# A change to a kernel

A Trainium2 kernel in raw Bass. Each change is traced through the code before it is run; then its result is given, and at the end why.

## The inputs

From the reference program:

~~~python
kernel_name = 'mk_recurrent_d1_jaxref_r8_d7aa6b'
~~~

The reference program's inputs, by name, type and shape:

~~~text
L0_attn_x: float32 [16, 512, 128]
L0_attn_conv_w: float32 [128, 1, 4]
L0_attn_conv_b: float32 [128]
L0_attn_W_r: float32 [128, 128]
L0_attn_b_r: float32 [128]
L0_attn_W_i: float32 [128, 128]
L0_attn_b_i: float32 [128]
L0_attn_log_a: float32 [128]
L0_attn_W_out: float32 [128, 128]
L0_attn_gamma: float32 [128]
L0_ffn_wqkv: float32 [2, 128, 1536]
L0_ffn_q_scale: float32 [2, 64]
L0_ffn_k_scale: float32 [2, 64]
L0_ffn_wo: float32 [2, 512, 128]
L0_ffn_ln_g: float32 [2, 128]
L0_ffn_ln_b: float32 [2, 128]
L0_ffn_w1: float32 [2, 128, 682]
L0_ffn_b1: float32 [2, 682]
L0_ffn_w2: float32 [2, 341, 128]
L0_ffn_b2: float32 [2, 128]
~~~

## The kernel

This version passes the check below. Parts that the changes do not touch are left out, as marked.

~~~python
from contextlib import ExitStack
import numpy as np
import concourse.bass as bass
from concourse import mybir
F32 = mybir.dt.float32
BF16 = mybir.dt.bfloat16
F32R = mybir.dt.float32r
ALU = mybir.AluOpType
ACT = mybir.ActivationFunctionType
AX = mybir.AxisListType.X
NB, L, D = 16, 512, 128
TPB = L // 128
NT = NB * TPB
DEPTH, HEADS, DH, WIN = 2, 8, 64, 64
INNER = HEADS * DH
# ... lines 16 to 22 left out
def program(nc, d, out):
    ctx = ExitStack()
    with ctx:
        def sb(name, shape, dt=F32):
            return ctx.enter_context(nc.sbuf_tensor(name, shape, dt))
        def sem(name):
            return ctx.enter_context(nc.semaphore(name))
# ... lines 30 to 32 left out
        wqkv = sb("wqkv", [128, 2, 3 * INNER], F32R)
# ... lines 34 to 37 left out
        tabl = sb("tabl", [128, 2, TPB, 2, DH])
# ... lines 39 to 47 left out
        mv = sb("mv", [128, TPB, 2])
        rst = sb("rst", [128, TPB])
        nmr = sb("nmr", [128, TPB])
        ro = sb("ro", [128, NB, TPB])
# ... lines 52 to 57 left out
        oT = sb("oT", [128, 4, L])
        h2, sq, rsd = (sb(n_, [128, L]) for n_ in ("h2", "sq", "rsd"))
        hsh = sb("hsh", [128, 2, L])
        side = sb("side", [128, 3, L])
        hT = sb("hT", [128, 2, 2, L], F32R)
        ps = ctx.enter_context(nc.psum_tensor("ps", [128, 8, 512], F32))
        def sp_(name, shape, dt=F32):
            return phase.enter_context(nc.sbuf_tensor(name, shape, dt))
        with ExitStack() as phase:
            t1, t2, t3, sqk = (sp_(n_, [128, 1024]) for n_ in ("t1", "t2", "t3", "sqk"))
            P, PT = (sp_(n_, [128, 8, 128]) for n_ in ("P", "PT"))
            qT = sp_("qT", [128, 4, 128])
            kT = sp_("kT", [128, 4, 64 + 256])
            Vn, Vs = (sp_(n_, [128, TPB, INNER]) for n_ in ("Vn", "Vs"))
# ... lines 72 to 82 left out
        xr = [side[:, 0, :], side[:, 1, :]]
        xnb = side[:, 2, :]
        wk = [side[:, 0, :], side[:, 1, :]]
        wraw = B[:, 0:3 * INNER]
        qs0, qs1 = B[:, 2048:2304], oT[:, 2, 0:256]
        gl = [side[:, 0, :], side[:, 1, :], room[:, 0:L]]
        ti = [oT[:, 0, :], oT[:, 1, :]]
        cv = [oT[:, 3, :], side[:, 2, :]]
        xe = [oT[:, 0, :], oT[:, 1, :]]
        ge = [oT[:, 2, :], oT[:, 3, :]]
# ... lines 93 to 96 left out
        def seq(buf, b):
            return buf[:, b * L:(b + 1) * L]
        def tiles(buf):
# ... lines 100 to 107 stand in the diff
        HALF = (slice(0, 64), 0), (slice(64, 128), 1)
        s_xin = [sem("s_xin0"), sem("s_xin1")]
        s_idf, s_tab, s_qks, s_mask, s_wts, s_w1, s_w2, s_gam, s_wq1, s_hsh, s_h2, s_xa = (
            sem(n_) for n_ in ("s_idf", "s_tab", "s_qks", "s_mask", "s_wts", "s_w1", "s_w2", "s_gam", "s_wq1", "s_hsh", "s_h2", "s_xa"))
        s_wq0 = [sem(f"s_wq0{c}") for c in range(3)]
        s_vlo = [sem(f"s_vlo{t}") for t in range(TPB)]
        s_vhi = [sem(f"s_vhi{t}") for t in range(TPB)]
        s_out = [sem("s_out0"), sem("s_out1")]
        s_qkv, s_vm, s_sim, s_tpq, s_tpk, s_tpp, s_av = (
            sem(n_) for n_ in ("s_qkv", "s_vm", "s_sim", "s_tpq", "s_tpk", "s_tpp", "s_av"))
        s_wo, s_mu, s_va, s_tx, s_mmo, s_ug, s_ua, s_y, s_gr, s_gi, s_te, s_b1 = (
# ... lines 119 to 137 stand in the diff
            def ln_turn(b, bank):
                e.wait_ge(s_nrm, b + 1)
                for t in range(TPB):
                    k = e.transpose(ps[:, bank, t * 128:(t + 1) * 128], xnb[:, t * 128:(t + 1) * 128], idf[:])
                k.then_inc(s_tx, 1)
            def product(o, b, t, n):
                for j, (p, q) in enumerate(THREE):
                    k = mm(o, hT[:, b % 2, p, t * 128:(t + 1) * 128], wqkv[:, q, n * 512:(n + 1) * 512], j == 0, j == 2)
                return k
            def qk_proj(l, i):
                b, t = divmod(i, TPB)
                n = l * NT + i
                if t == 0:
                    e.wait_ge(s_h, l * NB + b + 1)
                if n:
                    e.wait_ge(s_t2, 2 * n)
# ... lines 154 to 163 stand in the diff
                e.wait_ge(s_kt, min(n + 2, l * NT + NT))
                for g in range(8):
                    if g % 4 == 0:
                        e.wait_ge(s_pn, 2 * n + g // 4 + 1)
                    k = e.transpose(ps[:, 5 + g // 4, (g % 4) * 128:(g % 4 + 1) * 128], P[:, g, :], idf[:])
                k.then_inc(s_tpp, 1)
            def turn_qk(l, i):
                n = l * NT + i
                c0 = tq[i % 2]
                e.wait_ge(s_tn, n + 1)
# ... lines 174 to 181 left out
            def sims(l, i):
                n, t = l * NT + i, i % TPB
# ... lines 184 to 189 left out
                for hh, (p, _) in enumerate(HALF):
                    for w in range(2):
                        mm(ps[64 * w:64 * w + 64, 3 + hh, :].rearrange("p (c k) -> p c k", c=4), idb[p, p],
                           mask[p, min(t + w, 1), :].unsqueeze(1).to_broadcast([64, 4, 128]), True, False)
                for c in range(4):
                    for hh, (p, _) in enumerate(HALF):
                        for w in range(2):
                            k0 = (t % 2) * 128 + w * 64
                            k = mm(ps[64 * w:64 * w + 64, 3 + hh, c * 128:(c + 1) * 128], qT[p, c, 64 * w:64 * w + 64],
# ... lines 199 to 201 left out
            def attend(l, i):
                n = l * NT + i
                b, t = divmod(i, TPB)
                m = l * NB + b
                e.wait_ge(s_PT, n + 1)
                e.wait_ge(s_vhi[t], 16 * (m + 1))
                if t:
# ... lines 209 to 231 stand in the diff
                for c in range(4):
                    k = mm(ps[:, bank, 0:256], wo[:, l, c, :], oT[:, c, u * 256:u * 256 + 256], c == 0, c == 3)
                k.then_inc(s_wo, 1)
            def mean(l, b, bank):
                e.wait_ge(s_h2, 32 * (l * NB + b + 1))
                mm(ps[:, bank, :], avg[:], h2[:]).then_inc(s_mu, 1)
            def var(l, b, bank):
                e.wait_ge(s_sqh, l * NB + b + 1)
                mm(ps[:, bank, :], avg[:], rsd[:]).then_inc(s_va, 1)
            def bias1(l):
                e.wait_ge(s_w1, 16 * (l + 1))
                e.wait_ge(s_t2, 2 * (l + 1) * NT)
                for h in range(2):
                    for j, (o, n) in enumerate(CH):
                        k = mm(ps[0:n, 1, 3 * h + j:3 * h + j + 1], w1[:, h * HID + o:h * HID + o + n], lcol(l, 1))
                k.then_inc(s_b1, 1)
            def rec_out(b, bank):
                e.wait_ge(s_hs, b + 1)
                a = seq(A, b)
                for t in range(TPB):
                    k = mm(ps[:, bank, t * 128:(t + 1) * 128], a[:, t * 128:(t + 1) * 128], wr[:, 2, :])
                k.then_inc(s_mmo, 1)
            def up(l, b):
                m = l * NB + b
                if b == 0:
                    e.wait_ge(s_wlo, 4 * (l + 1))
                e.wait_ge(s_hnlo, m + 1)
                def three(bank, o, n):
                    for c, (p, q) in enumerate(THREE):
                        k = mm(ps[0:n, bank, :], w1r[:, q, o:o + n], hnr[:, b % 2, p, :], c == 0, c == 2)
                    return k
                for j, (o, n) in enumerate(CH):
                    if b:
                        e.wait_ge(s_gl, 3 * (m - 1) + j + 1)
                    elif j < 2:
# ... lines 267 to 271 left out
                        e.wait_ge(s_hxf, 3 * (m - 1) + j + 1)
                    elif j == 0:
                        e.wait_ge(s_t2, 2 * (l + 1) * NT)
# ... lines 275 to 281 stand in the diff
                if b == 0:
                    e.wait_ge(s_w2, 16 * (l + 1))
                if b:
                    e.wait_ge(s_xf, m)
                for j, (o, n) in enumerate(CH):
                    e.wait_ge(s_hxf, 3 * m + j + 1)
                    k = mm(ps[:, 6, :], w2[0:n, j, :], hxf[0:n, b % 2, j, :], j == 0, j == 2)
                k.then_inc(s_y, 1)
            def gates(b):
                e.wait_ge(s_cv, 4 * (b + 1))
                if b == 0:
                    e.wait_ge(s_xadd, 2 * NB)
                elif b == 1:
                    e.wait_ge(s_hc, NB)
                elif b == 2:
                    e.wait_ge(s_rv, NB)
                else:
                    e.wait_ge(s_ti, b)
                mm(ps[:, 7, :], wr[:, 0, :], cv[b % 2]).then_inc(s_gr, 1)
            def gates2(b):
                e.wait_ge(s_r, b + 1)
                mm(ps[:, 7, :], wr[:, 1, :], cv[b % 2]).then_inc(s_gi, 1)
            def end_turn(b):
                e.wait_ge(s_xf, NB + b + 1)
                if b == 0:
                    e.wait_ge(s_rv, 2 * NB)
                else:
                    e.wait_ge(s_eg, b)
                x = seq(X, b)
                for t in range(TPB):
# ... lines 312 to 385 stand in the diff
                    if b < NB:
                        up(l, b)
                    if l == 0 and b == NB:
                        e.wait_ge(s_hxf, 3 * NB)
                        qk_proj(1, 0)
                    if 0 <= b - 1 < NB:
# ... lines 392 to 394 left out
                        if l == 0 and b == 3:
                            gates(b - 1)
                        if l == 0:
# ... lines 398 to 404 stand in the diff
                            e.wait_ge(s_ti, 1)
                        mean(l, NB - 1, 7)
                    if b == 2:
                        if l == 0:
                            e.wait_ge(s_ti, 2)
                        var(l, NB - 1, 7)
                    if l and 0 <= b - 2 < NB:
                        end_turn(b - 2)
        def scalar(e):
            act = e.activation
            def ln_root(b):
                e.wait_ge(s_st, b + 1)
                act(rst[:], mv[:, :, 1], ACT.Ln, bias=eps_ln).then_inc(s_ln0, 1)
                e.wait_ge(s_ln0, b + 1)
                act(rst[:], rst[:], ACT.Exp, scale=-0.5).then_inc(s_ln, 1)
# ... lines 420 to 439 stand in the diff
                w = wk[b % 2]
                e.wait_ge(s_a2n, b + 1)
                act(w, w, ACT.Ln, bias=one).then_inc(s_rt0, 1)
                e.wait_ge(s_rt0, b + 1)
                act(w, w, ACT.Exp, scale=0.5, bias=mln2).then_inc(s_rt, 1)
            def rec_square(b, bank):
                e.wait_ge(s_oa, b + 1)
                if b:
                    e.wait_ge(s_osum, b)
                act(xnb, ps[:, bank, :], ACT.Square).then_inc(s_osq, 1)
            def rec_rms(b):
                e.wait_ge(s_osum, b + 1)
                act(ro[:, b, :], ro[:, b, :], ACT.Ln, scale=1.0 / D, bias=eps_rms).then_inc(s_rms0, 1)
                e.wait_ge(s_rms0, b + 1)
                act(ro[:, b, :], ro[:, b, :], ACT.Exp, scale=-0.5).then_inc(s_rms, 1)
            def rec_scale(b):
                e.wait_ge(s_rms, b + 1)
                e.wait_ge(s_oa, b + 1)
                for t in range(TPB):
                    a = A[:, b * L + t * 128:b * L + (t + 1) * 128]
                    k = act(a, a, ACT.Copy, scale=ro[:, b, t:t + 1])
                k.then_inc(s_s, 1)
            def root_var(l, b, bank):
                m = l * NB + b
                e.wait_ge(s_va, m + 1)
                act(rsd[:], ps[:, bank, :], ACT.Ln, bias=eps_ln).then_inc(s_rv, 1)
                e.wait_ge(s_rv, m + 1)
                act(rsd[:], rsd[:], ACT.Exp, scale=-0.5).then_inc(s_rs, 1)
            def square_hc(l, b):
                m = l * NB + b
                e.wait_ge(s_hc, m + 1)
                if m:
                    e.wait_ge(s_hn, m)
                act(rsd[:], sq[:], ACT.Square).then_inc(s_sqh, 1)
# ... lines 474 to 479 left out
            def norm_rt(l, i):
                n = l * NT + i
                e.wait_ge(s_ss, n + 1)
                if n:
                    e.wait_ge(s_tn, n)
                act(rr[:], ss[:], ACT.Ln, scale=65536.0).then_inc(s_rr0, 1)
                e.wait_ge(s_rr0, n + 1)
                act(rr[:], rr[:], ACT.Exp, scale=-0.5, bias=ln2x8).then_inc(s_rr, 1)
            def keep_p(l, i):
# ... lines 489 to 492 left out
                act(PT[:], ps[:, 5:7, :].rearrange("p s (g q) -> p (s g) q", g=4), ACT.Copy).then_inc(s_PT, 1)
            def exps(l, i, s):
# ... lines 495 to 500 left out
                for g in range(4 * s, 4 * s + 4):
                    k = act(P[:, g, :], ps[:, 3 + s, (g % 4) * 128:(g % 4 + 1) * 128], ACT.Exp,
                            bias=nm[:, g:g + 1], accum_out=den[:, g:g + 1])
                k.then_inc(s_e, 1)
            def keep_v(l, i):
                n, t = l * NT + i, i % TPB
                m = n // TPB
                e.wait_ge(s_vm, n + 1)
                if m:
                    e.wait_ge(s_av, n - 3)
                if n >= 4:
# ... lines 512 to 518 stand in the diff
                if n:
                    e.wait_ge(s_sim, 2 * n)
                act(qT[:], ps[:, 5, :].rearrange("p (c q) -> p c q", c=4), ACT.Copy).then_inc(s_qk, 1)
            def keep_o(l, i):
                n = l * NT + i
                b, t = divmod(i, TPB)
                m = l * NB + b
# ... lines 526 to 532 stand in the diff
                e.wait_ge(s_hn, m + 1)
                if b > 1:
                    e.wait_ge(s_ua, 3 * (m - 1))
                act(hnr[:, b % 2, 0, :], seq(B, b), ACT.Copy).then_inc(s_hnhi, 1)
            def gelu(l, b, j):
# ... lines 538 to 543 left out
                act(gl[j][0:n, :], ps[0:n, 3 + j, :], ACT.Gelu, bias=b1g[0:n, 1, j:j + 1]).then_inc(s_gl, 1)
            def gates(b):
                e.wait_ge(s_gr, b + 1)
                e.wait_ge(s_hnlo, b + 1)
                act(seq(B, b), ps[:, 7, :], ACT.Tanh, scale=0.5, bias=hbr).then_inc(s_r, 1)
            def gates2(b):
# ... lines 550 to 552 left out
                act(ti[b % 2], ps[:, 7, :], ACT.Tanh, scale=0.5, bias=hbi).then_inc(s_ti, 1)
            def end_turn(b):
                e.wait_ge(s_te, b + 1)
                if b > 1:
                    e.wait_ge(s_out[b % 2], 16 * (b // 2))
                act(ge[b % 2], ps[:, 7, :], ACT.Tanh, scale=0.5).then_inc(s_th, 1)
# ... lines 559 to 572 stand in the diff
            for l in range(DEPTH):
                if l:
# ... lines 575 to 595 stand in the diff
                        if i and (b := hit(i, 0)) is not None:
                            rec_root2(b)
                        if (b := hit(i, 9)) is not None:
                            rec_rms(b)
# ... lines 600 to 611 stand in the diff
                        square(l, i + 1)
                    if l and i == 0:
                        rec_decay(0)
                    if l and i == 1:
                        rec_root2(0)
                    if l == 0 and i == 0:
                        e.wait_ge(s_dcy, 1)
                        act(ez, ax, ACT.Exp, scale=-1.0).then_inc(s_ez, 1)
                    if l == 0 and i == 1:
                        e.wait_ge(s_dcy, 2)
# ... lines 622 to 635 stand in the diff
                    if b < NB:
                        for j in range(3):
                            gelu(l, b, j)
                    if l == 0 and 3 <= b < 6:
                        c = b - 3
                        e.wait_ge(s_wq1, 16 * (c + 1))
                        act(wqkv[:, 0, c * 512:(c + 1) * 512], oT[:, 2, :], ACT.Copy).then_inc(s_whi, 1)
                    if 0 <= b - 1 < NB:
# ... lines 644 to 647 left out
                            e.wait_ge(s_hxf, 3 * NB)
                            square(1, 0)
                        if l == 0 and b == 3:
# ... lines 651 to 658 stand in the diff
                        square_hc(l, NB - 1)
                    if b == 2:
                        root_var(l, NB - 1, 7)
# ... lines 662 to 665 left out
        def vector(e):
# ... lines 667 to 670 left out
            def set_decay(part):
                if part == 0:
                    e.wait_ge(s_mask, 48)
                    ts1(nx, LA, -1.0, ALU.mult).then_inc(s_dk, 1)
# ... lines 675 to 677 left out
                if part == 1:
                    e.wait_ge(s_ez, 1)
                    ts1(u, ez, 1.0, ALU.add).then_inc(s_dcy, 1)
                    e.wait_ge(s_dcy, 2)
                    e.reciprocal(ru, u)
                    ts1(dd, u, -1.0, ALU.add).then_inc(s_dk, 1)
                    e.wait_ge(s_dk, 2)
                    e.tensor_tensor(dd, ez, dd, ALU.subtract).then_inc(s_dk, 1)
                if part == 2:
                    e.wait_ge(s_lnu, 1)
                    e.wait_ge(s_dk, 3)
                    e.scalar_tensor_tensor(dd, dd, ru, lnu, ALU.mult, ALU.add).then_inc(s_dk, 1)
                    e.wait_ge(s_dk, 4)
                    e.tensor_tensor(dd, dd, mx, ALU.add).then_inc(s_dk, 1)
                    e.wait_ge(s_dk, 5)
                    ts1(half, dd, -4.0, ALU.mult)
                    ts1(hbr, BR, 0.5, ALU.mult)
                    ts1(hbi, BI, 0.5, ALU.mult)
            def ln_stats(b):
                xb = tiles(xr[b % 2])
                e.wait_ge(s_xin[b % 2], 16 * (b // 2 + 1))
                for t in range(TPB):
                    k = e.bn_stats(st[:, t, :], xb[:, t, :])
                k.then_inc(s_bn, 1)
                e.wait_ge(s_bn, b + 1)
                if b:
                    e.wait_ge(s_nrm, b)
                for t in range(TPB):
                    k = e.bn_aggr(mv[:, t, :], st[:, t, :])
                k.then_inc(s_st, 1)
            def ln_shift(b):
                e.wait_ge(s_ln, b + 1)
                e.scalar_tensor_tensor(nmr[:], mv[:, :, 0], -1.0, rst[:], ALU.mult, ALU.mult).then_inc(s_nmr, 1)
            def split_wqkv(l, c, x):
                n = slice(c * 512, (c + 1) * 512)
                e.wait_ge(s_whi, 4 * l + c + 1)
                e.tensor_tensor(wqkv[:, 1, n], x, wqkv[:, 0, n].bitcast(F32), ALU.subtract).then_inc(s_wlo, 1)
            def set_tables(l, qs):
# ... lines 716 to 718 left out
                for i in range(2):
                    for s in range(2):
                        k = e.tensor_tensor(tabl[:, i, :, s, :], tabl[:, i, :, s, :],
                                            qv[:, i, s, :].unsqueeze(1).to_broadcast([128, TPB, DH]), ALU.mult)
                k.then_inc(s_tabm, 1)
            def rotate(l, i, part):
# ... lines 725 to 738 left out
                if n and s == 0:
                    e.wait_ge(s_add, n)
                e.tensor_tensor(o2[:, :, :, 32 * s:32 * s + 32], qk[:, :, :, 32 - 32 * s:64 - 32 * s],
                                S[:, :, 32 * s:32 * s + 32].unsqueeze(2).to_broadcast([128, 2, HEADS, 32]),
                                ALU.mult).then_inc(s_t2, 1)
            def norm_sum(l, i):
# ... lines 745 to 748 left out
                e.tensor_reduce(ss[:], heads(sqk[:]), AX, ALU.add).then_inc(s_ss0, 1)
# ... lines 750 to 758 left out
            def invert(l, i, s):
                n = l * NT + i
                e.wait_ge(s_e, 2 * n + s + 1)
                if n:
                    e.wait_ge(s_pn, 2 * n - 1 + s)
                e.reciprocal(rden[:, 4 * s:4 * s + 4], den[:, 4 * s:4 * s + 4]).then_inc(s_rd, 1)
            def keep_k(l, i):
# ... lines 766 to 768 left out
                if i == 0:
                    e.wait_ge(s_zero, l + 1)
# ... lines 771 to 776 left out
            def proj_add(l, b, u, bank):
                m = l * NB + b
                x = X[:, b * L + u * 256:b * L + u * 256 + 256]
                e.wait_ge(s_wo, 2 * m + u + 1)
                if l == 0:
                    e.wait_ge(s_xa, 16 * (b + 1))
                e.tensor_tensor(x, ps[:, bank, 0:256], x, ALU.add).then_inc(s_xadd, 1)
            def centre(l, b, bank):
                m = l * NB + b
                e.wait_ge(s_mu, m + 1)
                if m:
                    e.wait_ge(s_hn, m)
                e.tensor_tensor(sq[:], h2[:], ps[:, bank, :], ALU.subtract).then_inc(s_hc, 1)
            def scale_hc(l, b):
                m, hn = l * NB + b, seq(B, b)
                e.wait_ge(s_rs, m + 1)
                if l:
                    e.wait_ge(s_hs, b + 1)
                e.tensor_tensor(hn, sq[:], rsd[:], ALU.mult).then_inc(s_hn, 1)
            def bias1(l):
# ... lines 797 to 802 left out
                e.tensor_tensor(b1g[0:85, :, 2:3], sums[0:85, :, 2:3], given[0:85, :, 2:3], ALU.add).then_inc(s_b1g, 1)
            def rec_root(b):
                w = wk[b % 2]
                e.wait_ge(s_a2, b + 1)
                ts(w, w, 1.0, -1.0, ALU.min, ALU.mult).then_inc(s_a2n, 1)
            def rec_scan(b):
                a, r = seq(A, b), seq(B, b)
                e.wait_ge(s_in, b + 1)
                e.tensor_tensor_scan(a, r, a, 0.0, ALU.mult, ALU.add).then_inc(s_hs, 1)
            def rec_sum(b):
                e.wait_ge(s_osq, b + 1)
                e.tensor_reduce(ro[:, b, :], tiles(xnb), AX, ALU.add).then_inc(s_osum, 1)
            def rec_gamma(b, bank):
                e.wait_ge(s_mmo, b + 1)
                if b == 0:
                    e.wait_ge(s_gh, 1)
                e.tensor_tensor(tiles(seq(A, b)), tiles(ps[:, bank, :]), gam[:].unsqueeze(1).to_broadcast([128, TPB, 128]),
                                ALU.mult).then_inc(s_oa, 1)
            def hidden(l, b, j):
# ... lines 822 to 825 left out
                e.wait_ge(s_gl, 3 * m + j + 1)
                if b > 1:
                    e.wait_ge(s_y, m - 1)
                e.scalar_tensor_tensor(hxf[0:n, b % 2, j, :], ps[0:n, j, :], b1g[0:n, 0, j:j + 1], gl[j][0:n, :],
                                       ALU.add, ALU.mult).then_inc(s_hxf, 1)
            def down_add(l, b):
                x = seq(X, b)
                e.wait_ge(s_y, l * NB + b + 1)
                e.scalar_tensor_tensor(x, ps[:, 6, :], lcol(l, 2), x, ALU.add, ALU.add).then_inc(s_xf, 1)
            def conv(b):
# ... lines 836 to 838 left out
                ts(y, x, cw[3], CB, ALU.mult, ALU.add).then_inc(s_cv, 1)
                for q, j in enumerate((2, 1, 0)):
                    e.wait_ge(s_cv, 4 * b + q + 1)
                    e.scalar_tensor_tensor(y[:, 3 - j:], x[:, :L - 3 + j], cw[j], y[:, 3 - j:], ALU.mult, ALU.add).then_inc(s_cv, 1)
            def gates2(b):
                e.wait_ge(s_ti, b + 1)
                e.scalar_tensor_tensor(seq(A, b), ti[b % 2], 1.0, cv[b % 2], ALU.add, ALU.mult).then_inc(s_xi, 1)
            def end_out(b):
                g = ge[b % 2]
                e.wait_ge(s_th, b + 1)
                e.scalar_tensor_tensor(g, g, 1.0, ps[:, 7, :], ALU.add, ALU.mult).then_inc(s_eg, 1)
                e.wait_ge(s_eg, b + 1)
                e.wait_ge(s_s, b + 1)
                e.tensor_tensor(g, g, seq(A, b), ALU.mult).then_inc(s_em, 1)
                e.wait_ge(s_em, b + 1)
                e.wait_ge(s_xin[b % 2], 16 * (NB // 2 + b // 2 + 1))
                e.tensor_tensor(g, g, xe[b % 2], ALU.add).then_inc(s_eo, 1)
# ... lines 856 to 858 left out
            e.memset(hsh[64:128, :, 0:1], 0.0).then_inc(s_cst, 1)
# ... lines 860 to 867 left out
                rotate(0, 0, p)
            split_wqkv(0, 2, wraw[:, 1024:1536])
# ... lines 870 to 885 stand in the diff
                        if 0 < i < NT:
                            rotate(l, i, 1 + s)
# ... lines 888 to 899 left out
                    if (b := hit(i, 11)) is not None:
                        scale_hc(l, b)
                    if l == 0:
                        if (b := hit(i, -8)) is not None and b > 1:
                            ln_stats(b)
                        if (b := hit(i, -7)) is not None and b > 1:
                            ln_shift(b)
                    else:
                        if (b := hit(i, -1)) is not None:
                            rec_root(b)
                        if i > 1 and (b := hit(i, 1)) is not None:
                            rec_scan(b)
                        if (b := hit(i, 7)) is not None:
# ... lines 913 to 915 left out
                    if i == NT + 1:
                        e.wait_ge(s_whi, 4 * l + 4)
                        e.scalar_tensor_tensor(w1r[:, 1, :], w1[:], lcol(l, 0), w1r[:, 0, :].bitcast(F32),
                                               ALU.mult, ALU.subtract).then_inc(s_wlo, 1)
                if l == 0:
                    e.wait_ge(s_gam, 16)
                    ts1(gam[:], gam[:], 0.5, ALU.mult).then_inc(s_gh, 1)
                bias1(l)
                scale_hc(l, NB - 2)
                for b in range(NB + 3):
# ... lines 926 to 930 left out
                    if l == 0 and 3 <= b < 6:
                        split_wqkv(1, b - 3, oT[:, 2, :])
# ... lines 933 to 943 left out
                    if b == 0:
                        proj_add(l, NB - 1, 1, 7)
# ... lines 946 to 949 left out
                    if b == 1:
                        centre(l, NB - 1, 7)
# ... lines 952 to 955 left out
        def gpsimd(e):
            def tt(o, a, b_, op):
                return e.tensor_tensor(o, a, b_, op)
            def add_qk(l, i):
# ... lines 960 to 962 left out
                tt(r1[:], r1[:], t2[:], ALU.add).then_inc(s_add, 1)
            def scale_qk(l, i):
                n = l * NT + i
                v = heads(tq[i % 2])
                e.wait_ge(s_add, n + 1)
                e.wait_ge(s_rr, n + 1)
                tt(v, v, rr[:].unsqueeze(2).to_broadcast([128, 16, DH]), ALU.mult).then_inc(s_tn, 1)
            def normalise(l, i, s):
                n = l * NT + i
# ... lines 972 to 979 stand in the diff
                e.wait_ge(s_dec, b + 1)
                if b == 0:
                    e.wait_ge(s_hxf, 3 * NB)
                else:
                    e.wait_ge(s_in, max(b - 1, 1))
                tt(w, r, r, ALU.mult).then_inc(s_a2, 1)
            def rec_input(b):
                a = seq(A, b)
                e.wait_ge(s_rt, b + 1)
                tt(a, a, wk[b % 2], ALU.mult).then_inc(s_in, 1)
            def split_hn(l, b):
# ... lines 991 to 996 stand in the diff
                    scale_qk(1, 0)
                    e.wait_ge(s_y, NB)
# ... lines 999 to 1006 stand in the diff
                    if i < NT and not (l and i == 0):
                        add_qk(l, i)
                        scale_qk(l, i)
                    if l:
                        if (b := hit(i, -2)) is not None:
                            rec_a2(b)
                        if i and (b := hit(i, 0)) is not None:
                            rec_input(b)
                        if i == 0:
                            rec_a2(0)
# ... lines 1017 to 1023 stand in the diff
                for b in range(NB + 3):
# ... lines 1025 to 1031 stand in the diff
            def load_tables(l, qs):
                qv = qs.rearrange("p (i s e) -> p i s e", i=2, s=2)
                e.dma_start(tabl[:], d["tab"]).then_inc(s_tab, 16)
# ... lines 1035 to 1045 left out
            def shift_h(l, b):
                m = l * NB + b
                if l == 0:
                    e.wait_ge(s_x, b + 1)
                else:
                    e.wait_ge(s_xf, b + 1)
                if m:
                    e.wait_ge(s_hsh, 32 * m)
                if m > 1:
                    e.wait_ge(s_h, m - 1)
                shift_rows(hsh[:, b % 2, :], seq(X, b), s_hsh)
# ... lines 1057 to 1060 left out
            def shift_h2(l, b):
                m = l * NB + b
                e.wait_ge(s_xadd, 2 * m + 2)
                if m:
                    e.wait_ge(s_hc, m)
                    e.wait_ge(s_h2, 32 * m)
                shift_rows(h2, seq(X, b), s_h2)
            def shift_v(l, i):
                n, t = l * NT + i, i % TPB
                m = n // TPB
                e.wait_ge(s_v, n + 1)
                if m:
                    e.wait_ge(s_av, n - 3)
                if t == 0:
                    e.wait_ge(s_zero, l + 1)
                if t:
                    e.dma_start(Vs[0:64, t, :], Vn[64:128, t - 1, :]).then_inc(s_vlo[t], 16)
                e.dma_start(Vs[64:128, t, :], Vn[0:64, t, :]).then_inc(s_vhi[t], 16)
            load_x(0, xr[0], 0)
# ... lines 1080 to 1083 left out
            load_x(1, xr[1], 1)
# ... lines 1085 to 1088 left out
            for t_, n in ((avg, "avg"), (wo, "wo"), (wr, "wr")):
                e.dma_start(t_[:], d[n]).then_inc(s_wts, 16)
# ... lines 1091 to 1093 left out
            for b in range(2):
                e.wait_ge(s_nrm, b + 1)
                load_x(b + 2, xr[b], b)
            for l in range(DEPTH):
                for i in range(NT + 3):
# ... lines 1099 to 1105 left out
                    if l == 0 and (b := hit(i, -6)) is not None and 1 < b < NB - 2:
                        e.wait_ge(s_nrm, b + 1)
                        load_x(b + 2, xr[b % 2], b % 2)
                shift_h2(l, NB - 1)
                if l == 0:
                    e.wait_ge(s_wo, 2 * NB)
                    for c in range(3):
                        if c:
                            e.wait_ge(s_wlo, 4 + c)
                        e.dma_start(oT[:, 2, :], d["wqkv"][:, 1, c * 512:(c + 1) * 512]).then_inc(s_wq1, 16)
                    e.wait_ge(s_wlo, 7)
# ... lines 1117 to 1122 left out
                else:
# ... lines 1124 to 1126 left out
                    for b in range(NB):
                        e.wait_ge(s_eo, b + 1)
                        e.dma_start(od[b], tiles(ge[b % 2])).then_inc(s_out[b % 2], 16)
# ... lines 1130 to 1149 left out
def constants():
# ... lines 1151 to 1158 left out
    scale = np.power(base[None, :].astype(np.float64), power[:, None].astype(np.float64))
    scale = np.concatenate([scale, scale], -1)
# ... lines 1161 to 1205 left out
~~~

## The check

Each version is built for the chip and then run in the instruction-level simulator with its race detector on. The run must end, and the outputs must be finite and agree with the reference within bounds. A version can fail by a data race, a semaphore race, a deadlock, NaN or inf, wrong values, a read of memory that it has not written, or a refusal by the build. The simulator fills memory that was never written with NaN and refuses most reads of bytes that still belong to an earlier tile.

## Change 1, to the kernel above

~~~diff
--- before.py
+++ after.py
@@ -100,8 +100,6 @@
             return buf.rearrange("p (t d) -> p t d", t=TPB)
         def heads(buf):
             return buf.rearrange("p (h e) -> p h e", e=DH)
-        def vbank(i):
-            return 2 if i % 2 else 7
         def hit(i, first):
             b, r = divmod(i - first, 4)
             return b if r == 0 and 0 <= b < NB else None
@@ -119,19 +117,19 @@
             sem(n_) for n_ in ("s_wo", "s_mu", "s_va", "s_tx", "s_mmo", "s_ug", "s_ua", "s_y", "s_gr", "s_gi", "s_te", "s_b1"))
         s_sq, s_rr0, s_rr, s_PT, s_v, s_qk, s_o, s_e = (
             sem(n_) for n_ in ("s_sq", "s_rr0", "s_rr", "s_PT", "s_v", "s_qk", "s_o", "s_e"))
-        s_x, s_nrm, s_sqh, s_rv, s_rs, s_ln0, s_ln, s_ez, s_lnu, s_whi, s_hnhi, s_gl, s_r, s_ti = (
-            sem(n_) for n_ in ("s_x", "s_nrm", "s_sqh", "s_rv", "s_rs", "s_ln0", "s_ln", "s_ez", "s_lnu", "s_whi",
+        s_x, s_sqh, s_rv, s_rs, s_ln0, s_ln, s_ez, s_lnu, s_whi, s_hnhi, s_gl, s_r, s_ti = (
+            sem(n_) for n_ in ("s_x", "s_sqh", "s_rv", "s_rs", "s_ln0", "s_ln", "s_ez", "s_lnu", "s_whi",
                                "s_hnhi", "s_gl", "s_r", "s_ti"))
-        s_dec, s_rt0, s_rt, s_hi, s_osq, s_rms0, s_rms, s_s, s_th = (
-            sem(n_) for n_ in ("s_dec", "s_rt0", "s_rt", "s_hi", "s_osq", "s_rms0", "s_rms", "s_s", "s_th"))
+        s_dec, s_rt0, s_rt, s_osq, s_rms0, s_rms, s_s, s_th = (
+            sem(n_) for n_ in ("s_dec", "s_rt0", "s_rt", "s_osq", "s_rms0", "s_rms", "s_s", "s_th"))
         s_cst, s_tabm, s_nmr, s_t2, s_ss0, s_ss, s_nm, s_rd, s_kt, s_wlo = (
             sem(n_) for n_ in ("s_cst", "s_tabm", "s_nmr", "s_t2", "s_ss0", "s_ss", "s_nm", "s_rd", "s_kt", "s_wlo"))
         s_bn, s_st, s_dcy, s_dk, s_xadd, s_hc, s_hn, s_b1g, s_gh, s_oa = (
             sem(n_) for n_ in ("s_bn", "s_st", "s_dcy", "s_dk", "s_xadd", "s_hc", "s_hn", "s_b1g", "s_gh", "s_oa"))
         s_hxf, s_xf, s_cv, s_xi, s_a2n, s_hs, s_osum, s_eg, s_em, s_eo = (
             sem(n_) for n_ in ("s_hxf", "s_xf", "s_cv", "s_xi", "s_a2n", "s_hs", "s_osum", "s_eg", "s_em", "s_eo"))
-        s_zero, s_add, s_tn, s_pn, s_h, s_hnlo, s_a2, s_in = (
-            sem(n_) for n_ in ("s_zero", "s_add", "s_tn", "s_pn", "s_h", "s_hnlo", "s_a2", "s_in"))
+        s_zero, s_nrm, s_add, s_tn, s_pn, s_hi, s_h, s_hnlo, s_a2, s_in = (
+            sem(n_) for n_ in ("s_zero", "s_nrm", "s_add", "s_tn", "s_pn", "s_hi", "s_h", "s_hnlo", "s_a2", "s_in"))
         def tensor(e):
             def mm(o, lhsT, rhs, start=True, stop=True):
                 return e.matmul(o, lhsT, rhs, start=start, stop=stop, skip_group_check=True)
@@ -154,10 +152,24 @@
                 product(ps[:, 0, :], b, t, 0)
                 product(ps[:, 1, :], b, t, 1).then_inc(s_qkv, 1)
             def v_proj(l, i):
+                n = l * NT + i
                 b, t = divmod(i, TPB)
                 if l == 0 and i == 0:
                     e.wait_ge(s_wlo, 3)
-                product(ps[:, vbank(i), :], b, t, 2).then_inc(s_vm, 1)
+                if i >= 4:
+                    e.wait_ge(s_o, n - 3)
+                elif i:
+                    e.wait_ge(s_v, n)
+                product(ps[:, 7, :], b, t, 2).then_inc(s_vm, 1)
+            def side_free(l, i):
+                if (b := hit(i, 5)) is not None:
+                    e.wait_ge(s_xadd, 2 * (l * NB + b) + 1)
+                elif (b := hit(i, 7)) is not None:
+                    e.wait_ge(s_xadd, 2 * (l * NB + b) + 2)
+                elif (b := hit(i, 8)) is not None:
+                    e.wait_ge(s_hc, l * NB + b + 1)
+                elif (b := hit(i, 10)) is not None:
+                    e.wait_ge(s_rv, l * NB + b + 1)
             def turn_p(l, i):
                 n = l * NT + i
                 e.wait_ge(s_qk, min(n + 2, l * NT + NT))
@@ -209,23 +221,16 @@
                     e.wait_ge(s_vlo[t], 16 * (m + 1))
                 else:
                     e.wait_ge(s_zero, l + 1)
-                z, last = i + 2, l * NB
-                if (r := hit(z, 5)) is not None:
-                    e.wait_ge(s_xadd, 2 * (last + r) + 1)
-                elif (r := hit(z, 7)) is not None:
-                    e.wait_ge(s_xadd, 2 * (last + r) + 2)
-                elif (r := hit(z, 8)) is not None:
-                    e.wait_ge(s_hc, last + r + 1)
-                elif (r := hit(z, 10)) is not None:
-                    e.wait_ge(s_rv, last + r + 1)
+                if i + 3 < NT:
+                    e.wait_ge(s_v, n + 4)
                 else:
-                    e.wait_ge(s_v, n + 3)
+                    e.wait_ge(s_o, n)
                 for c in range(4):
                     for w in range(2):
                         for hh in range(2):
                             V = Vn if w else Vs
                             h = 2 * c + hh
-                            k = mm(ps[64 * hh:64 * hh + 64, vbank(i), c * 128 + w * 64:c * 128 + w * 64 + 64],
+                            k = mm(ps[64 * hh:64 * hh + 64, 7, c * 128 + w * 64:c * 128 + w * 64 + 64],
                                    V[:, t, h * DH:(h + 1) * DH], PT[:, 4 * hh + c, 64 * w:64 * w + 64])
                 k.then_inc(s_av, 1)
             def proj(l, b, u, bank):
@@ -275,7 +280,7 @@
                     elif j == 1:
                         e.wait_ge(s_b1g, l + 1)
                     else:
-                        e.wait_ge(s_o, (l + 1) * NT)
+                        e.wait_ge(s_rv, l * NB + NB - 1)
                     three(j, o, n).then_inc(s_ua, 1)
             def down(l, b):
                 m = l * NB + b
@@ -312,74 +317,62 @@
                     k = e.transpose(ps[:, 7, t * 128:(t + 1) * 128], x[:, t * 128:(t + 1) * 128], idf[:])
                 k.then_inc(s_te, 1)
             e.wait_ge(s_idf, 16)
-            ln_turn(0, 7)
+            ln_turn(0, 2)
             qk_proj(0, 0)
             for l in range(DEPTH):
                 if l:
                     e.wait_ge(s_ti, NB)
+                v_proj(l, 0)
                 for i in range(NT + 3):
-                    n = l * NT + i
                     if l and i == 1:
                         e.wait_ge(s_xf, NB)
                         e.wait_ge(s_gl, 3 * NB)
                         e.wait_ge(s_hxf, 3 * NB)
                     if 0 <= i - 3 < NT:
                         turn_p(l, i - 3)
-                    if i < NT:
-                        if i >= 4:
-                            e.wait_ge(s_o, n - 3)
-                        elif i >= 2:
-                            e.wait_ge(s_v, n - 1)
-                        if l == 0:
-                            b = 1 if i == 1 else hit(i, -5)
-                            if b is not None and b >= 1:
-                                ln_turn(b, vbank(i))
-                        else:
-                            b = hit(i, 6)
-                            if b is not None:
-                                rec_out(b, vbank(i))
-                    elif l and (b := hit(i, 6)) is not None:
-                        e.wait_ge(s_o, n - 3)
-                        rec_out(b, vbank(i))
+                    extra = False
+                    if l == 0:
+                        b = 1 if i == 1 else hit(i, -5)
+                        if b is not None and b >= 1:
+                            e.wait_ge(s_x, b)
+                            side_free(l, i - 1)
+                            ln_turn(b, 2)
+                            extra = True
+                    elif (b := hit(i, 6)) is not None:
+                        side_free(l, i - 1)
+                        rec_out(b, 2)
+                        extra = True
                     if 0 <= i - 2 < NT:
                         sims(l, i - 2)
-                    if i < NT:
-                        if l == 0 and i == 0:
-                            e.wait_ge(s_x, 1)
-                        elif l == 0 and i == 1:
-                            e.wait_ge(s_x, 2)
-                        elif l == 0 and (b := hit(i, -5)) is not None and b > 1:
-                            e.wait_ge(s_x, b + 1)
-                        elif l and (b := hit(i, 6)) is not None:
-                            e.wait_ge(s_osq, b + 1)
-                        v_proj(l, i)
                     if 0 <= i - 3 < NT:
                         attend(l, i - 3)
+                    if i >= 5:
+                        if not extra:
+                            side_free(l, i - 1)
+                        elif l == 0:
+                            e.wait_ge(s_x, hit(i, -5) + 1)
+                        else:
+                            e.wait_ge(s_osq, hit(i, 6) + 1)
+                    if (b := hit(i, 8)) is not None:
+                        if l == 0 and b == 0:
+                            e.wait_ge(s_wts, 48)
+                        mean(l, b, 2)
+                    if (b := hit(i, 5)) is not None:
+                        e.wait_ge(s_o, l * NT + 4 * b + 2)
+                        if l == 0 and b == 0:
+                            e.wait_ge(s_wts, 48)
+                            e.wait_ge(s_x, 2)
+                        proj(l, b, 0, 2)
+                    if (b := hit(i, 7)) is not None:
+                        e.wait_ge(s_o, l * NT + 4 * b + 4)
+                        proj(l, b, 1, 2)
+                    if (b := hit(i, 10)) is not None:
+                        var(l, b, 2)
                     if 0 <= i - 1 < NT:
                         turn_qk(l, i - 1)
                     if i + 1 < NT:
                         qk_proj(l, i + 1)
-                    if i >= 5:
-                        if i < NT:
-                            e.wait_ge(s_v, n + 1)
-                        else:
-                            e.wait_ge(s_o, n - 3)
-                        if l and i >= NT and (b := hit(i, 6)) is not None:
-                            e.wait_ge(s_osq, b + 1)
-                    if (b := hit(i, 8)) is not None:
-                        if l == 0 and b == 0:
-                            e.wait_ge(s_wts, 48)
-                        mean(l, b, vbank(i))
-                    if (b := hit(i, 5)) is not None:
-                        e.wait_ge(s_o, l * NT + 4 * b + 2)
-                        if l == 0 and b == 0:
-                            e.wait_ge(s_wts, 48)
-                        proj(l, b, 0, vbank(i))
-                    if (b := hit(i, 7)) is not None:
-                        e.wait_ge(s_o, l * NT + 4 * b + 4)
-                        proj(l, b, 1, vbank(i))
-                    if (b := hit(i, 10)) is not None:
-                        var(l, b, vbank(i))
+                        v_proj(l, i + 1)
                     if i == NT + 2:
                         bias1(l)
                 for b in range(NB + 3):
@@ -398,7 +391,6 @@
                             gates2(b - 1)
                     if b == 0:
                         e.wait_ge(s_o, l * NT + NT)
-                        e.wait_ge(s_rv, l * NB + NB - 1)
                         proj(l, NB - 1, 1, 7)
                     if b == 1:
                         if l == 0:
@@ -420,20 +412,6 @@
             def ln_keep(b, bank):
                 e.wait_ge(s_tx, b + 1)
                 act(seq(X, b), ps[:, bank, :], ACT.Copy).then_inc(s_x, 1)
-            def ln_apply(b):
-                xb = tiles(xr[b % 2])
-                e.wait_ge(s_nmr, b + 1)
-                if b:
-                    e.wait_ge(s_tx, b)
-                for t in range(TPB):
-                    k = act(xnb[:, t * 128:(t + 1) * 128], xb[:, t, :], ACT.Identity, scale=rst[:, t:t + 1], bias=nmr[:, t:t + 1])
-                k.then_inc(s_nrm, 1)
-            def shift_hi(l, b):
-                m = l * NB + b
-                e.wait_ge(s_hsh, 32 * (m + 1))
-                if m > 1:
-                    e.wait_ge(s_vm, 4 * m - 4)
-                act(hT[:, b % 2, 0, :], hsh[:, b % 2, :], ACT.Copy).then_inc(s_hi, 1)
             def rec_decay(b):
                 act(seq(B, b), seq(B, b), ACT.Exp, scale=half, bias=half).then_inc(s_dec, 1)
             def rec_root2(b):
@@ -512,7 +490,7 @@
                     e.wait_ge(s_vhi[t], 16 * m)
                     if t < 3:
                         e.wait_ge(s_vlo[t + 1], 16 * m)
-                act(Vn[:, t, :], ps[:, vbank(i), :], ACT.Copy).then_inc(s_v, 1)
+                act(Vn[:, t, :], ps[:, 7, :], ACT.Copy).then_inc(s_v, 1)
             def keep_q(l, i):
                 n = l * NT + i
                 e.wait_ge(s_tpq, n + 1)
@@ -526,7 +504,7 @@
                 e.wait_ge(s_av, n + 1)
                 if b:
                     e.wait_ge(s_wo, 2 * (m - 1) + t // 2 + 1)
-                act(oT[:, :, t * 128:(t + 1) * 128], ps[:, vbank(i), :].rearrange("p (c q) -> p c q", c=4),
+                act(oT[:, :, t * 128:(t + 1) * 128], ps[:, 7, :].rearrange("p (c q) -> p c q", c=4),
                     ACT.Copy).then_inc(s_o, 1)
             def split_hn(l, b):
                 m = l * NB + b
@@ -559,14 +537,11 @@
             e.preload_act_table_set(ATTN)
             e.wait_ge(s_cst, 1)
             ln_root(0)
-            ln_apply(0)
             for c in range(2):
                 e.wait_ge(s_wq0[c], 16)
                 act(wqkv[:, 0, c * 512:(c + 1) * 512], wraw[:, c * 512:(c + 1) * 512], ACT.Copy).then_inc(s_whi, 1)
-            ln_keep(0, 7)
+            ln_keep(0, 2)
             ln_root(1)
-            shift_hi(0, 0)
-            ln_apply(1)
             square(0, 0)
             e.wait_ge(s_wq0[2], 16)
             act(wqkv[:, 0, 1024:1536], wraw[:, 1024:1536], ACT.Copy).then_inc(s_whi, 1)
@@ -575,21 +550,21 @@
                     e.preload_act_table_set(ATTN)
                     norm_rt(1, 0)
                 for i in range(NT + 3):
+                    if i < NT:
+                        keep_v(l, i)
                     if 0 <= i - 3 < NT:
                         keep_p(l, i - 3)
                     if l == 0:
                         b = 1 if i == 1 else hit(i, -5)
                         if b is not None and b >= 1:
-                            ln_keep(b, vbank(i))
+                            ln_keep(b, 2)
                     elif (b := hit(i, 6)) is not None:
-                        rec_square(b, vbank(i))
+                        rec_square(b, 2)
                     if (b := hit(i, 11)) is not None:
-                        root_var(l, b, vbank(i - 1))
+                        root_var(l, b, 2)
                     if l == 0:
                         if (b := hit(i, -7)) is not None and b > 1:
                             ln_root(b)
-                        if (b := hit(i, -6)) is not None and b > 1:
-                            ln_apply(b)
                     else:
                         if (b := hit(i, -3)) is not None:
                             rec_decay(b)
@@ -600,12 +575,10 @@
                     if 0 <= i - 2 < NT:
                         exps(l, i - 2, 0)
                         exps(l, i - 2, 1)
-                    if i < NT:
-                        keep_v(l, i)
+                    if 0 <= i - 3 < NT:
+                        keep_o(l, i - 3)
                     if 0 <= i - 1 < NT:
                         keep_q(l, i - 1)
-                    if 0 <= i - 3 < NT:
-                        keep_o(l, i - 3)
                     if i < NT and not (l and i == 0):
                         norm_rt(l, i)
                     if i + 1 < NT:
@@ -622,14 +595,12 @@
                         act(lnu, u, ACT.Ln).then_inc(s_lnu, 1)
                     if (b := hit(i, 9)) is not None:
                         square_hc(l, b)
-                    if i % 4 == 1 and i // 4 + 1 < NB:
-                        shift_hi(l, i // 4 + 1)
                     if i == NT + 1:
                         e.wait_ge(s_tpk, (l + 1) * NT)
                         split_hn(l, 0)
                         e.wait_ge(s_w1, 16 * (l + 1))
                         act(w1r[:, 0, :], w1[:], ACT.Copy, scale=lcol(l, 0)).then_inc(s_whi, 1)
-                root_var(l, NB - 2, 7)
+                root_var(l, NB - 2, 2)
                 for b in range(NB + 3):
                     if b + 1 < NB:
                         split_hn(l, b + 1)
@@ -651,8 +622,6 @@
                             gates(b - 1)
                         if l == 0:
                             gates2(b - 1)
-                    if l == 0 and b == 8:
-                        shift_hi(1, 0)
                     if l and b < NB:
                         rec_scale(b)
                     if b == 1:
@@ -870,16 +839,16 @@
             norm_sum(0, 0)
             for l in range(DEPTH):
                 for i in range(NT + 3):
+                    if (b := hit(i, 9)) is not None:
+                        centre(l, b, 2)
+                    if (b := hit(i, 6)) is not None:
+                        proj_add(l, b, 0, 2)
+                    if (b := hit(i, 8)) is not None:
+                        proj_add(l, b, 1, 2)
                     if 0 < i < NT:
                         rotate(l, i, 0)
-                    if (b := hit(i, 9)) is not None:
-                        centre(l, b, vbank(i - 1))
                     if l and (b := hit(i, 6)) is not None:
-                        rec_gamma(b, vbank(i))
-                    if (b := hit(i, 6)) is not None:
-                        proj_add(l, b, 0, vbank(i - 1))
-                    if (b := hit(i, 8)) is not None:
-                        proj_add(l, b, 1, vbank(i - 1))
+                        rec_gamma(b, 2)
                     for s in range(2):
                         if 0 <= i - 2 < NT:
                             row_max(l, i - 2, s)
@@ -972,8 +941,22 @@
                 g = slice(4 * s, 4 * s + 4)
                 e.wait_ge(s_rd, 2 * n + s + 1)
                 tt(P[:, g, :], P[:, g, :], rden[:, g].unsqueeze(2).to_broadcast([128, 4, 128]), ALU.mult).then_inc(s_pn, 1)
-            def shift_lo(l, b):
-                e.wait_ge(s_hi, l * NB + b + 1)
+            def ln_apply(b):
+                xb = tiles(xr[b % 2])
+                e.wait_ge(s_nmr, b + 1)
+                if b:
+                    e.wait_ge(s_tx, b)
+                for t in range(TPB):
+                    k = e.tensor_scalar(xnb[:, t * 128:(t + 1) * 128], xb[:, t, :], rst[:, t:t + 1], nmr[:, t:t + 1],
+                                        ALU.mult, ALU.add)
+                k.then_inc(s_nrm, 1)
+            def shift_split(l, b):
+                m = l * NB + b
+                e.wait_ge(s_hsh, 32 * (m + 1))
+                if m > 1:
+                    e.wait_ge(s_vm, 4 * m - 4)
+                e.tensor_scalar(hT[:, b % 2, 0, :], hsh[:, b % 2, :], 1.0, 0.0, ALU.mult, ALU.add).then_inc(s_hi, 1)
+                e.wait_ge(s_hi, m + 1)
                 tt(hT[:, b % 2, 1, :], hsh[:, b % 2, :], hT[:, b % 2, 0, :].bitcast(F32), ALU.subtract).then_inc(s_h, 1)
             def rec_a2(b):
                 w, r = wk[b % 2], seq(B, b)
@@ -991,6 +974,7 @@
                 m = l * NB + b
                 e.wait_ge(s_hnhi, m + 1)
                 tt(hnr[:, b % 2, 1, :], seq(B, b), hnr[:, b % 2, 0, :].bitcast(F32), ALU.subtract).then_inc(s_hnlo, 1)
+            ln_apply(0)
             for l in range(DEPTH):
                 if l:
                     add_qk(1, 0)
@@ -999,8 +983,11 @@
                 e.memset(kT[:, :, 0:64], 0.0)
                 e.memset(Vs[0:64, 0, :], 0.0).then_inc(s_zero, 1)
                 if l == 0:
-                    shift_lo(0, 0)
+                    shift_split(0, 0)
+                    ln_apply(1)
                 for i in range(NT + 3):
+                    if l == 0 and (b := hit(i, -6)) is not None and b > 1:
+                        ln_apply(b)
                     if 0 <= i - 2 < NT:
                         normalise(l, i - 2, 0)
                         normalise(l, i - 2, 1)
@@ -1017,7 +1004,7 @@
                         if i == 1:
                             rec_input(0)
                     if i % 4 == 2 and i // 4 + 1 < NB:
-                        shift_lo(l, i // 4 + 1)
+                        shift_split(l, i // 4 + 1)
                     if i == NT + 1:
                         e.wait_ge(s_hnhi, l * NB + 1)
                         split_hn(l, 0)
@@ -1025,7 +1012,7 @@
                     if b + 1 < NB:
                         split_hn(l, b + 1)
                     if l == 0 and b == 9:
-                        shift_lo(1, 0)
+                        shift_split(1, 0)
         def sync(e):
             def load_x(b, buf, k):
                 e.dma_start(tiles(buf), xd[b]).then_inc(s_xin[k], 16)
~~~

### Trace

1. Hunks in order.
 - `vbank` goes, and s_nrm and s_hi move to the gpsimd name list.
 - `v_proj` and `attend` both use bank 7, with new s_o/s_v waits; `side_free` is new.
 - `up` j=2 waits s_rv at bank 2.
 - The PE driver issues `v_proj(l, 0)` ahead, then `v_proj(l, i + 1)` after `qk_proj(l, i + 1)`; side products use bank 2.
 - Scalar loses `ln_apply` and `shift_hi`; keep_v goes first in the trip and keep_o precedes keep_q.
 - Vector moves centre and proj_add ahead of rotate.
 - Gpsimd gains `ln_apply` and `shift_split`.

2. Bank 7. On PE at trip i the order is attend(i-3), then v_proj(i+1). With i=3, v_proj(4) waits s_o >= 1, which is keep_o(0), the reader of attend(0). v_proj(1) waits s_v >= 1. attend(0) waits s_v >= 4, so V0..V3 have been copied. Middle, i=30: attend(27) waits s_v 31, keep_v(30), and v_proj(31) waits s_o 28, keep_o(27). Last: attend(61) waits s_o 61, keep_o(60). v_proj(1,0) follows s_ti >= NB, the last reader of gates2's bank. The alternation is ordered.

3. Does bank 7 deadlock? Scalar trip 30 runs keep_v(30) (v_proj issued on PE trip 29, needing keep_o(26) from scalar trip 29), keep_p(27), exps(28), keep_o(27). PE trip 30 supplies turn_p(27), sims(28), attend(27) in that order. No backward edge shows.

4. Bank 2. ln_turn(2) runs at i=3 and proj(0,0) at i=5. At i=5 `extra` is false and side_free(4) waits nothing; the explicit wait is s_x >= 2, although ln_keep(2) gives 3. Is the overwrite open? attend(2) on PE trip 5 waits s_PT >= 3, from keep_p(2) on scalar trip 5, behind ln_keep(2) on trip 3; ScalarE is strict FIFO, so the copy is ordered. Middle, i=7: ln_turn(3), then s_x >= 4, then proj(0,1). In layer 1, i=6: side_free(5) waits s_xadd 33, rec_out(0), then s_osq 1, and rec_square waits s_oa, so both readers are covered. Tail: `up` j=2 waits s_rv for root_var(NB-2, 2). Ordered.

5. ln_apply on gpsimd. It reads rst and nmr while scalar's ln_root(1) writes rst. ln_root(1) waits s_st 2; the second bn_aggr set waits `e.wait_ge(s_nrm, b)` with b=1, which ln_apply(0) raises. ln_shift(1) follows s_ln 2. xnb is rewritten after s_tx 1. The tensor_scalar takes two fp32 [128,1] scalars in SBUF. These are ordered.

6. shift_split. hsh arrives under s_hsh 32(m+1). hT slot reuse waits s_vm 4m-4, and for m=2 that is 4, the last V product of block 0, behind its qk products on PE. The lo part waits s_hi m+1. The writer order inside gpsimd holds.

7. The removed waits of the prologue. `qk_proj(0, 0)` reads, through THREE, both wqkv[:, 0, 0:1024] and wqkv[:, 1, 0:1024]. Its lines are `if t == 0: e.wait_ge(s_h, 1)` and `if n: ...`, followed by the products; the line numbers leave no room for another. `s_wlo >= 3` is in v_proj, after it. What orders the lo half, which vector writes in split_wqkv(0, 0..1) with s_wlo?

8. Before the change, s_h 1 came from shift_lo after s_hi 1, and scalar raised s_hi in `shift_hi(0, 0)`, placed after `ln_root(1)`. ln_root(1) waits s_st >= 2 from vector's ln_stats(1). That vector prologue is partly left out, but if the splits sit before ln_stats(1), as the passing version needs for this order, s_st 2 carried them to PE.

9. After the change, s_h 1 comes from gpsimd's shift_split(0,0), which waits only s_hsh 32 and its own s_hi. s_hsh comes from shift_h(0,0), which waits s_x 1, raised by ln_keep(0, 2). On scalar that instruction is before `ln_root(1)`, so s_st 2 is no longer in the chain. Ahead of ln_keep(0) stand the two hi copies (s_whi 1, 2), so the hi half is ordered. The lo half merely starts from those s_whi values and runs beside ln_keep(0).

10. Could s_nrm 1 or s_nmr 1 carry the splits? In the passing code, scalar's ln_apply(0) waited s_nmr 1 and came before the whi copies. A split waiting s_whi 1 ahead of ln_shift(0) on vector would have hung that version. The splits therefore follow ln_shift(0), and s_nmr 1 says nothing of them. s_tx, s_idf and s_cst do not carry them either. The sync lines before shift_h(0,0) are partly left out; no printed one waits s_wlo.

11. In time, vector's two subtractions probably end well before the shift DMA (about 2 µs) and gpsimd's two passes, so the values may be right. The Trainium skill's overview says engines run in parallel and are synchronised only through semaphores, so elapsed time is not an order. PE's read of wqkv[:, 1, 0:1024] and vector's write have no happens-before edge.

12. Layer 1's counterpart: shift_hi(1,0) goes, but qk_proj(1,0) follows `e.wait_ge(s_hxf, 3 * NB)`, and vector's splits at b=3..5 stand before the last hidden. That one closes. v_proj(0,0) waits s_wlo 3; vector's split c=2 follows rotate(0,0), needing s_qkv 1, issued before it. No hang there.

13. Ranking: banks 2 and 7 and the moved LN close. The lost s_st path leaves the very first product of the layer unordered against split_wqkv, on every schedule. The forecast is a race report on wqkv's lo half; the residual doubt is a hidden sync wait that would supply the order.

Verdict before the run: it fails with a data race (chance of passing: 17 in 100).

### Result

The version failed with a data race.

~~~text
RaceCondition: Single-core race (core 0)
READ(wqkv) without proper synchronization with prior op WRITE(wqkv) which is DVE instruction #17, but this READ is only synchronized with DVE instructions through #16.
Prior Instruction I-17408 : DVE TensorTensor wait:S[s_whi]>=1 out=[dt.float32r@wqkv_set+1536:[[3072, 128], [1, 512]]] in=[dt.float32@B_set:[[8192, 128], [1, 512]], dt.float32@wqkv_set:[[3072, 128], [1, 512]]] op=AluOpType.subtract  update:S[s_wlo]++1
Current Instruction I-60 :  PE Matmult out=[dt.float32@ps_set:[[4096, 128], [1, 512]]] in=[dt.float32r@wqkv_set+1536:[[3072, 128], [1, 512]], dt.float32r@hT_set:[[2048, 128], [1, 128]]] start_tensor_calc=False stop_tensor_calc=False tile_size=(128, 128) tile_position=(0, 0) 
~~~

## Trying a fix

Steps 7 to 9 found this fault. The message shows I-60, PE's first product reading `wqkv+1536`, unordered with DVE #17, I-17408, whose increment of s_wlo is never awaited there. `qk_proj(0, 0)` reads both 512-column lo blocks, so PE must wait for s_wlo 2 just before it.

~~~diff
--- before.py
+++ after.py
@@ -319,4 +319,5 @@
             e.wait_ge(s_idf, 16)
             ln_turn(0, 2)
+            e.wait_ge(s_wlo, 2)
             qk_proj(0, 0)
             for l in range(DEPTH):
~~~

Count 2 covers both lo blocks, and through s_whi the hi blocks as well. The third increment follows rotate(0, 0), which needs s_qkv 1 from this call, so it comes after the wait. The first two splits likely stand before that rotate in left-out lines; their needs are met by then. The remaining risk is a second lost order elsewhere, perhaps around bank 2 or the moved gpsimd work. Chance of passing: 82 in 100.

The patched version deadlocked.

~~~text
DeadlockException: Deadlock detected!
simulate(): machine quiescent with 11 timeline(s) still parked — deadlock:
  Core 0: PE waits for ACT, ACT waits for PE.
  Core 0: PE is stuck at I-813 (EventSemaphore, just before kernel.py:139): s_rv (Sem156) is 0 and must be >= 1. ACT I-12181 (Activation, kernel.py:444) would add 1, but comes 1 instruction after I-12179, where ACT is stuck; 31 more instructions would add to it.
  Core 0: ACT is stuck at I-12179 (Activation, kernel.py:415): s_tx (Sem137) is 4 and must be >= 5. PE I-817 (Matmult, kernel.py:139) would add 1, but comes 4 instructions after I-813, where PE is stuck; 11 more instructions would add to it.
[cut]
~~~

### A second try, on top of the first

The run shows the first fault gone: PE passed the s_wlo wait and went on until a second, hidden fault showed. At i=11 of layer 0, PE runs side_free(0, 10), which waits for s_rv 1, before ln_turn(4, 2) raises s_tx to 5. ACT in the same trip runs ln_keep(4, 2), waiting for s_tx 5, before root_var(0, 0, 2), which raises s_rv. Each waits for the other; the side_free wait that the change put before ln_turn closes the ring. It recurs every fourth trip. Bank 2 must be read by root_var before the turn overwrites it, so that wait has to stay. A repair must let ACT run root_var before ln_keep; var(0, 0, 2) was issued in trip 10. In layer 1 rec_square and root_var never share a trip. The message is cut after ACT's entry.

~~~diff
--- before.py
+++ after.py
@@ -556,4 +556,6 @@
                     if 0 <= i - 3 < NT:
                         keep_p(l, i - 3)
+                    if (b := hit(i, 11)) is not None:
+                        root_var(l, b, 2)
                     if l == 0:
                         b = 1 if i == 1 else hit(i, -5)
@@ -562,6 +564,4 @@
                     elif (b := hit(i, 6)) is not None:
                         rec_square(b, 2)
-                    if (b := hit(i, 11)) is not None:
-                        root_var(l, b, 2)
                     if l == 0:
                         if (b := hit(i, -7)) is not None and b > 1:
~~~

In trip 11 PE issues turn_p(8) before its s_rv wait, so keep_p(8) and then root_var(0) can run, after which ln_turn(4) and ln_keep(4) follow. The other `side_free` waits are met by vector's centre and proj_add at the head of a trip. rsd still waits for s_va and its own s_rv. The run stopped at trip 11, so later trips, layer 1 and the tail are untested; a third fault there is the main risk. Chance of passing: 80 in 100.

The patched version passed the check.

The run confirms that both faults are gone in the simulator; the patched version was not run on a chip. The patch cures them and keeps the change whole. Waiting for `s_wlo` 2 gives up the overlap of the first bank's products with the second lo split. The `root_var` move adds no wait, since `ln_turn` already waited for `s_rv`. That splits 0 and 1 precede `rotate(0, 0)` was guessed at left-out lines. No printed place needs the same mend.

## Why change 1 failed

The deciding rule is in the Trainium skill's overview: engines run in parallel and only semaphores order them, so unsynchronised access is a real hazard. Before the change the link to PE ran through `ln_root(1)`, `shift_hi(0, 0)` and `shift_lo(0, 0)`, likely with the splits ahead of it on DVE, whose order is left out. `shift_split(0, 0)` dropped that link. A chip could read stale lo weights, though usual timing may hide it; not run.

The second fault follows another rule: each engine runs its own stream in order, so two engines hang when each waits for a release that stands behind the other's own wait. Before the change `ln_turn(b, vbank(i))` and `var(l, b, vbank(i))` took different banks, 2 in odd trips and 7 in even ones, so this turn did not wait for `root_var`. With both in bank 2 the turn has to wait, and ACT has to read the variance before it waits for the turn.

The trace in hindsight. The forecast of a data race was right. Steps 7 to 9 decided it. Steps 8 and 10 rest on left-out DVE lines; the message fits them and settles that no hidden sync wait supplied the order. Step 11's "values may be right" is a guess, not run.

In step 13, "banks 2 and 7 and the moved LN close" is false. Step 4 looked only at overwriting, and the orders it names hold; it did not ask whether the waits on bank 2 can all be met, and they could not be past trip 11 of layer 0. The first try's run showed that deadlock once the race was gone. The patched version places `root_var` ahead of `ln_keep` in the trip and passed. Step 3 asked about deadlock for bank 7 alone.

To carry over. When a producer moves to another engine, list what its old queue position carried transitively to each consumer, and look for a wait, direct or through a chain of other waits, that still orders every operand. For a bank shared by several products, run each kind of trip, comparing the order of waits on one engine with the order of releases on the other.
